# A change to a kernel

A Trainium2 kernel in Tile. Each change is traced through the code before it is run; then its result is given, and at the end why.

## The inputs

The reference program's inputs, by name, type and shape:

~~~text
x: float32 [8, 256, 256]
ctx_1024: float32 [8, 77, 256]
fside_BxS2_0: float32 [8, 77]
mask_BxS2_bk0: bool [8, 77]
g_xattn: float32 [4]
g_ffn: float32 [4]
L0_xattn_Wq: float32 [256, 256]
L0_xattn_bq: float32 [256]
L0_xattn_Wk: float32 [256, 256]
L0_xattn_bk: float32 [256]
L0_xattn_Wv: float32 [256, 256]
L0_xattn_bv: float32 [256]
L0_ffn_gate_w: float32 [8, 256]
L0_ffn_gate_bias: float32 [8]
L0_ffn_w1: float32 [8, 256, 256]
L0_ffn_w3: float32 [8, 256, 256]
L0_ffn_w2: float32 [8, 256, 256]
L0_ffn_sw1: float32 [512, 256]
L0_ffn_sw3: float32 [512, 256]
L0_ffn_sw2: float32 [256, 512]
L1_xattn_Wq: float32 [256, 256]
L1_xattn_Wk: float32 [256, 256]
L1_xattn_Wv: float32 [256, 256]
L1_xattn_Wo: float32 [256, 256]
L1_ffn_centroids: float32 [8, 256]
L1_ffn_ln_g: float32 [8, 256]
L1_ffn_ln_b: float32 [8, 256]
L1_ffn_w1: float32 [8, 256, 1024]
L1_ffn_b1: float32 [8, 1024]
L1_ffn_w2: float32 [8, 1024, 256]
L1_ffn_b2: float32 [8, 256]
L2_xattn_ln_x_g: float32 [256]
L2_xattn_ln_x_b: float32 [256]
L2_xattn_ln_l_g: float32 [256]
L2_xattn_ln_l_b: float32 [256]
L2_xattn_q_gamma: float32 [64]
L2_xattn_k_gamma: float32 [64]
L2_xattn_W_q: float32 [256, 256]
L2_xattn_W_kv: float32 [256, 512]
L2_xattn_W_out: float32 [256, 256]
L2_xattn_b_out: float32 [256]
L2_ffn_Ws1: float32 [256, 128]
L2_ffn_Ws2: float32 [128, 256]
L2_ffn_W1: float32 [8, 256, 128]
L2_ffn_W2: float32 [8, 128, 256]
L2_ffn_Wr: float32 [256, 8]
L3_xattn_Wq: float32 [256, 256]
L3_xattn_bq: float32 [256]
L3_xattn_Wkv: float32 [256, 512]
L3_xattn_bkv: float32 [512]
L3_xattn_Wp: float32 [256, 256]
L3_xattn_bp: float32 [256]
L3_ffn_Wg: float32 [256, 8]
L3_ffn_bg: float32 [8]
L3_ffn_We: float32 [8, 256, 256]
L3_ffn_be: float32 [8, 256]
~~~

## The kernel

This version passes the check below. Parts that the changes do not touch are left out, as marked.

~~~python
from contextlib import ExitStack
import concourse.bass as bass
import concourse.tile as tile
from concourse import mybir
from concourse.masks import make_identity
from concourse._compat import with_exitstack
F32 = mybir.dt.float32
F32R = mybir.dt.float32r
BF16 = mybir.dt.bfloat16
I32 = mybir.dt.int32
AF = mybir.ActivationFunctionType
ALU = mybir.AluOpType
AX = mybir.AxisListType
P = 128
B, S, S2, D = 8, 256, 77, 256
NT = B * S // P
E = 8
EPS = 1e-5
NEG = -3.0e38
# ... lines 20 to 29 stand in the diff
    ("L0_bq", 2), ("L0_bk", 2), ("L2_xg", 2), ("L2_xb", 2), ("L2_lg", 2), ("L2_lb", 2),
    ("L3_bq", 2), ("L3_bk", 2),
):
    COLS[_name] = _n
    _n += _w
NCOLS = _n
ROWS = {}
_n = 0
for _name, _w in (
    ("g", 8), ("L0_gbias", 8), ("L3_bg", 8), ("L0_bv", 256), ("L2_bout", 256), ("L2_qg", 64),
    ("L2_kg", 64), ("L3_bv", 256), ("L3_bp", 256), ("fill", NT), ("page", 2 * E * E),
    ("first", TILES2), ("wrap", NB - 1),
):
    ROWS[_name] = (_n, _n + _w)
# ... lines 44 to 52 stand in the diff
    extra = list(extra)
    works = iter(works)
    more = True
    turn = 0
    while more or live or extra:
        if more and turn % every == 0:
            new = next(works, None)
            if new is None:
                more = False
            else:
                new = new if isinstance(new, list) else [new]
                live[:0] = new[:1]
                live += new[1:]
        turn += 1
        for w in list(live):
            if next(w, "end") == "end":
                live.remove(w)
        for w in list(extra):
            if next(w, "end") == "end":
                extra.remove(w)
def once(ready, work):
# ... lines 74 to 76 left out
def f32(ap):
    return ap.bitcast(F32)
@with_exitstack
def tile_gated_blocks(ctx: ExitStack, tc: tile.TileContext, a, out):
    nc = tc.nc
    const = ctx.enter_context(tc.tile_pool(name="const", bufs=1))
    act = ctx.enter_context(tc.tile_pool(name="act", bufs=1))
    small = ctx.enter_context(tc.tile_pool(name="small", bufs=4))
    dram = ctx.enter_context(tc.tile_pool(name="dram", bufs=1, space=bass.MemoryType.DRAM))
    ps2 = ctx.enter_context(tc.tile_pool(name="ps2", bufs=3, space=bass.MemoryType.PSUM))
    ps1 = ctx.enter_context(tc.tile_pool(name="ps1", bufs=5, space=bass.MemoryType.PSUM))
    def score_bank(name):
        return ps2.tile([P, 512], F32, tag="score", name=name)
    def one_bank(name):
        return ps1.tile([P, 512], F32, tag="one", name=name)
    def T(tag, shape, name, dt=F32):
        return act.tile(shape, dt, tag=tag, bufs=BUFS[tag], name=name)
# ... lines 94 to 98 left out
    rows = const.tile([P, NROWS], F32, tag="rows", name="rows")
# ... lines 100 to 102 left out
    def after(ins, earlier, why):
        tc.add_manual_dep(
            ins, earlier.name,
            mybir.DependencyInfo(mybir.DependencyClass.Sync, mybir.DependencyReason.DATA),
            reason=why,
        )
    def weights(src, name):
# ... lines 110 to 112 left out
    ident = const.tile([P, P], F32, tag="ident", name="ident")
    make_identity(nc, ident)
    identr = const.tile([P, P], F32R, tag="identr", name="identr")
# ... lines 116 to 122 left out
    ones = const.tile([P, P], BF16, tag="ones", name="ones")
# ... lines 124 to 141 left out
    head8 = blocks(8, 16, "head8")
    head4 = const.tile([P, 4], F32, tag="head4", name="head4")
# ... lines 144 to 147 left out
    def row(name, n=P):
        lo, hi = ROWS[name]
# ... lines 150 to 154 left out
    def lower(dst, src, high):
        nc.vector.tensor_tensor(dst, src, f32(high), ALU.subtract)
    def mm3(o, pairs, last=True):
        n = len(pairs)
        for i, ((lh, ll), (rh, rl)) in enumerate(pairs):
            nc.tensor.matmul(o, lh, rh, start=(i == 0), stop=False)
            nc.tensor.matmul(o, lh, rl, start=False, stop=False)
            nc.tensor.matmul(o, ll, rh, start=False, stop=last and i == n - 1)
# ... lines 163 to 165 left out
    def normalize(src, dst, n, name, np_=P, twice=None, by_act=True, also=None):
        mv = small.tile([P, 8, 2], F32, tag="mv", name=f"mv{name}")
        for j in range(n):
            st = small.tile([P, 6], F32, tag="st", name=f"st{name}_{j}")
# ... lines 170 to 172 left out
        last = []
# ... lines 174 to 207 left out
        xn = T(tag, [P, 2, D], f"xn_{name}_{b}")
        last = normalize(lambda j: x[2 * b + j], lambda j: xn[:, j, :], 2, f"{name}_{b}")
        return xn, last[-1]
    def transposed(src, name):
        pt = one_bank(f"pt_{name}").rearrange("p (c q) -> p c q", c=2)
# ... lines 213 to 218 left out
    def two_parts(pt, name, tags=("xTh", "xTl")):
# ... lines 220 to 225 left out
        src = a[f"wattn{layer}"]
        n = src.shape[2]
        st = weights(src.rearrange("p c n -> p (c n)"), f"wst{layer}")
# ... lines 229 to 231 left out
        if layer in (1, 3):
# ... lines 233 to 243 left out
        st = T(tags[0], shape, f"cxs_{name}")
# ... lines 245 to 251 left out
        half = B * S2 // 2
# ... lines 253 to 264 left out
    def normed_out(t, av, heads, w, gate, name):
        hd = D // heads
        avv = av[:, : heads * (hd + 1)].rearrange("p (h d) -> p h d", d=hd + 1)
        rec = small.tile([P, 16, 1], F32, tag="rec", name=f"rec_{name}_{t}")
        nc.vector.reciprocal(rec[:, :heads, :], avv[:, :, hd : hd + 1])
        o = T("o", [P, D], f"o_{name}_{t}")
        nc.vector.tensor_tensor(
            o.rearrange("p (h d) -> p h d", d=hd),
            avv[:, :, :hd],
            rec[:, :heads, :].to_broadcast([P, heads, hd]),
            ALU.mult,
        )
        yield
        po = one_bank(f"po_{name}_{t}")[:, :D].rearrange("p (c q) -> p c q", c=2)
        for c in range(2):
            nc.tensor.transpose(po[:, c, :], o[:, c * P : (c + 1) * P], ident)
        oh = T("oTh", [P, 2, P], f"oTh_{name}_{t}", F32R)
        ol = T("oTl", [P, 2, P], f"oTl_{name}_{t}", F32R)
        nc.scalar.copy(oh, po)
        lower(ol, po, oh)
        yield
        py = one_bank(f"py_{name}_{t}")
        mm3(py[:, :D], list(zip(chunks((oh, ol), 0, P), chunks(w, 768, 1024))))
        add_scaled(t, py[:, :D], gate)
    def attention0(extra):
        w = attn_weights(0)
        gate = th[:, 0:1]
# ... lines 292 to 304 left out
        done = set()
        def work(b, got):
            qT = got["q"]
            ps = one_bank(f"s_L0_{b}")
            psv = ps[:, : 2 * S2].rearrange("p (j k) -> p j k", k=S2)
# ... lines 310 to 319 left out
            first = nc.vector.tensor_reduce(m[:, :2, :], psv, AX.X, ALU.max).ins
            if not cleared:
                clear(first)
            sp = T("sp", [P, 2, S2], f"sp_L0_{b}")
# ... lines 324 to 328 left out
            pT = T("pT", [S2, 2 * P], f"pT_L0_{b}")
            nc.scalar.activation(pT, pt[:S2, : 2 * P], AF.Exp)
            yield
            for j in range(2):
                t = 2 * b + j
                av = one_bank(f"av_L0_{t}")
# ... lines 335 to 343 left out
        def prepare(b, got):
            xn, _ = norm_seq(b, "A0")
            yield
            xT = two_parts(transposed(xn, f"A0_{b}"), f"A0_{b}")
            yield
            qT = got["q"] = T("a", [P, 2, 256], f"qT_L0_{b}")
            pq = one_bank(f"pq_L0_{b}").rearrange("p (c q) -> p c q", c=2)
            for c in range(2):
                mm3(pq[:, c, :], list(zip(chunks(w, c * P, (c + 1) * P), chunks(xT, 0, 256))))
                nc.vector.tensor_scalar(qT[:, c, :], pq[:, c, :], col("L0_bq", c), None, ALU.add)
        def works():
            got = [{} for _ in range(B)]
            for n in range(B + 2):
                yield ([work(n - 2, got[n - 2])] if n > 1 else []) + (
                    [prepare(n, got[n])] if n < B else []
                )
        skewed(works(), 2, extra(done))
    def key_biases():
        src = T("b", [2, B * S2], "fside")
        nc.sync.dma_start(out=src, in_=a["fside"].partition_broadcast(2))
        kb = T("b", [2, B * S2], "kb", F32R)
        part = T("b", [2, B * S2], "fside_hi")
        nc.vector.tensor_copy(kb, src)
# ... lines 367 to 379 stand in the diff
        n = B * 8 * 34
        vp = R[:, :n].rearrange("p (b g d) -> p b g d", b=B, d=34)
        vr = R[:, n : 2 * n].rearrange("p (b h d) -> p b h d", b=B, d=17)
        nc.gpsimd.memset(R[:, :n], 0.0)
        nc.gpsimd.memset(vp[:K0, :, :, 16:17], 1.0)
        nc.gpsimd.memset(vp[K0:, :, :, 33:34], 1.0)
        mask16 = last8[: 8 * K1].unsqueeze(1).to_broadcast([8 * K1, 2, 8])
        nc.gpsimd.memset(R[:, n : 2 * n], 0.0)
        def put_keys(c, cs, pk):
            h, l = (k[:, c, cs] for k in khl)
            if kbias is None:
                nc.scalar.copy(h, pk)
                lower(l, pk, h)
            else:
                nc.scalar.activation(h, pk, AF.Identity, bias=col(kbias, c))
                nc.vector.scalar_tensor_tensor(
                    l, pk, col(kbias, c), f32(h), ALU.add, ALU.subtract
# ... lines 397 to 402 stand in the diff
            mm3(pv[:, :D], list(zip(chunks(cx, 0, P), chunks(w, 512, 768))))
            mm3(pv[: 8 * K1, D:], list(zip(chunks(cx, P, CD), chunks(w, 512, 768))))
            pvp = pv[:, :D].rearrange("p (g i d) -> p g i d", i=2, d=16)
            pvr = pv[: 8 * K1, D:].rearrange("p (h d) -> p h d", d=16)
            if vbias is None:
                for i in range(2):
                    s = slice(K0 * i, K0 * (i + 1))
                    nc.scalar.copy(vp[s, b, :, 17 * i : 17 * i + 16], pvp[s, :, i, :])
            else:
                vb = row(vbias).rearrange("p (g i d) -> p g i d", i=2, d=16)
                for i in range(2):
                    s = slice(K0 * i, K0 * (i + 1))
                    nc.vector.tensor_tensor(
                        vp[s, b, :, 17 * i : 17 * i + 16], pvp[s, :, i, :], vb[s, :, i, :], ALU.add
                    )
                nc.vector.tensor_tensor(
                    pv[: 8 * K1, D:], pv[: 8 * K1, D:], row(vbias, 8 * K1), ALU.add
                )
            nc.vector.tensor_tensor(
                vr[: 8 * K1, b, :, :16].rearrange("p (c h) d -> p c h d", c=2),
                pvr.rearrange("p (c h) d -> p c h d", c=2),
                mask16.unsqueeze(3).to_broadcast([8 * K1, 2, 8, 16]), ALU.mult,
            )
            nc.gpsimd.tensor_copy(
                vr[: 8 * K1, b, :, 16:17].rearrange("p (c h) d -> p c h d", c=2),
# ... lines 428 to 507 stand in the diff
            xn, normed[b] = norm_seq(b, f"A{layer}")
# ... lines 509 to 522 stand in the diff
            q = got["q"] = (
                T("qh", [P, 2, 256], f"qh_{L}_{b}", F32R),
                T("ql", [P, 2, 256], f"ql_{L}_{b}", F32R),
            )
            pq = one_bank(f"pq_{L}_{b}").rearrange("p (c q) -> p c q", c=2)
            for c in range(2):
                mm3(pq[:, c, :], list(zip(chunks(w, c * P, (c + 1) * P), chunks(xT, 0, 256))))
            if qbias is None:
                nc.scalar.copy(q[0], pq)
                lower(q[1], pq, q[0])
            else:
                for c in range(2):
                    nc.scalar.activation(
                        q[0][:, c, :], pq[:, c, :], AF.Identity, bias=qbias[:, c : c + 1]
                    )
                    nc.vector.scalar_tensor_tensor(
# ... lines 539 to 555 stand in the diff
            nc.gpsimd.tensor_tensor(
                ss[:np_, i : i + 16], ss[:np_, i : i + 16], half_down[:np_, :], ALU.pow
            )
    def attention2():
        w = attn_weights(2)
        gate = th[:, 2:3]
        bout = row("L2_bout")
        nc.vector.tensor_scalar(bout, bout, gate, None, ALU.mult)
# ... lines 564 to 570 stand in the diff
        vc = R[:S2, B * D : B * D + B * 260].rearrange("p (b h d) -> p b h d", b=B, d=65)
        cx = T("w", [S2, B, D], "cx")
        nc.sync.dma_start(out=cx, in_=a["ctx"])
        normalize(lambda b: cx[:, b, :], lambda b: cx[:, b, :], B, "cx", S2, by_act=False)
# ... lines 575 to 577 left out
        half = B * S2 // 2
        for c in range(2):
            for n in range(2):
                pt = one_bank(f"pt_cx_{c}_{n}")
                for i in range(4):
                    nc.tensor.transpose(
                        pt[:, i * S2 : (i + 1) * S2],
                        cx[:, 4 * n + i, c * P : (c + 1) * P],
                        ident[:S2, :S2],
                    )
                nc.scalar.activation(
                    cxT[:, c, n * half : (n + 1) * half], pt[:, :half],
# ... lines 590 to 615 left out
        nk = S + S2
        done = set()
        away = []
        def prepare(b, got, fetch):
            fetch(b, normed.get(b - 2))
            yield
            xn = T("xn", [P, 2, D], f"xn_A2_{b}")
# ... lines 623 to 659 left out
            nc.vector.tensor_tensor(
                qk.rearrange("p j (h d) -> p (j h) d", d=64),
                qk.rearrange("p j (h d) -> p (j h) d", d=64),
                ss.rearrange("p j h -> p (j h)").unsqueeze(2).to_broadcast([P, 16, 64]), ALU.mult,
            )
            k = qk[:, :, D:].rearrange("p j (h d) -> p j h d", d=64)
            nc.gpsimd.tensor_tensor(
                k, k, gam.unsqueeze(1).to_broadcast([P, 2, 4, 64]), ALU.mult
            )
            qs = T("b", [P, 2, 4, P], f"qs_{b}", F32R)
            kh = T("a", [P, 2, 4, P], f"kh_{b}", F32R)
            kl = T("kdl", [P, 2, 256], f"kl_{b}", F32R)
            qv = qk[:, :, :D].rearrange("p j (g i d) -> p j g i d", i=2, d=64)
            qsv = qs.rearrange("p j (g i) d -> p j g i d", i=2)
            for i in range(2):
                hi = qsv[:, :, :, i, 64 * i : 64 * i + 64]
                nc.scalar.copy(hi, qv[:, :, :, i, :])
                nc.vector.tensor_tensor(
                    qsv[:, :, :, i, 64 - 64 * i : 128 - 64 * i], qv[:, :, :, i, :], f32(hi),
                    ALU.subtract,
                )
            for i in range(2):
                nc.scalar.copy(kh[:, :, :, 64 * i : 64 * i + 64], k)
# ... lines 683 to 689 stand in the diff
                nc.scalar.copy(ckh[:, :, 64 * i : 64 * i + 64], kb)
            nc.vector.tensor_tensor(
                ckl.rearrange("p (h d) -> p h d", d=64), kb, f32(ckh[:, :, :64]), ALU.subtract
            )
            yield
            qT = T("a", [P, 4, 256], f"qT_L2_{b}", F32R)
            for g in range(2):
                pt = one_bank(f"ptq_L2_{b}_{g}").bitcast(F32R)
                for i in range(2):
                    for j in range(2):
                        nc.tensor.transpose(
                            pt[:, i * 256 + j * P : i * 256 + (j + 1) * P],
                            qs[:, j, 2 * g + i, :], identr,
                        )
                nc.scalar.copy(
# ... lines 705 to 707 left out
            kth = T("kdh", [P, 4, nk + 1], f"kth_{b}", F32R)
            ktl = T("kdl", [P, 2, nk + 1], f"ktl_{b}", F32R)
            for h in range(6):
                pt = one_bank(f"ptk_L2_{b}_{h}").bitcast(F32R)
                i = h % 2
                for j in range(2):
                    src = kh[:, j, h, :] if h < 4 else kl[:, j, i * P : (i + 1) * P]
                    nc.tensor.transpose(pt[:, j * P : (j + 1) * P], src, identr)
                src = ckh[:, h, :] if h < 4 else ckl[:, i * P : (i + 1) * P]
                nc.tensor.transpose(pt[:, S : nk + 1], src, identr[: S2 + 1, : S2 + 1])
                nc.scalar.copy(kth[:, h, :] if h < 4 else ktl[:, i, :], f32(pt[:, : nk + 1]))
            got["a"] = qT, kth, ktl, vl
# ... lines 720 to 726 stand in the diff
                    h = 2 * c + i
                    ps = score_bank(f"s_L2_{t}_{h}")
                    r = slice(64 * i, 64 * i + 64)
                    q = qT[:, h, j * P : (j + 1) * P]
                    nc.tensor.matmul(ps[:, : nk + 1], q, kth[:, h, :], start=True, stop=False)
                    nc.tensor.matmul(
                        ps[:, : nk + 1], q[r], ktl[r, c, :], start=False, stop=True
                    )
                    nc.vector.tensor_tensor(
                        ps[:, S:nk], ps[:, S:nk], away[0][:, b, :], ALU.add
                    )
                    nc.vector.tensor_reduce(m[:, h, :], ps[:, :nk], AX.X, ALU.max)
                    nc.vector.tensor_scalar(
# ... lines 740 to 746 stand in the diff
                for h in range(4):
                    nc.tensor.transpose(
# ... lines 749 to 755 stand in the diff
            av = one_bank(f"av_L2_{t}")
            for h in range(4):
# ... lines 758 to 764 stand in the diff
                    )
                if h == 1:
                    yield
            yield from normed_out(t, av, 4, w, gate, "L2")
            done.add(t)
        normed = {}
        def works(fetch):
            got = [{} for _ in range(B)]
            for n in range(B + 2):
                new = [prepare(n, got[n], fetch)] if n < B else []
                yield ([work(2 * n - 4, got[n - 2])] if n > 1 else []) + new
                yield [work(2 * n - 3, got[n - 2])] if n > 1 else []
        def run(fetch, extra):
            kept = T("sp", [P, B, S2], "kept", mybir.dt.uint8)
            nc.sync.dma_start(
                out=kept.rearrange("p b k -> p (b k)"), in_=a["mask"].partition_broadcast(P)
            )
            away.append(T("w", [P, B, S2], "away"))
            nc.vector.tensor_scalar(away[0], kept, 1.0, -NEG, ALU.subtract, ALU.mult)
            skewed(works(fetch), 2, extra(done))
        return run
    def rt(name, n=E, nt=TB, bufs=None):
        tag = "route" if n == E else "gate" if name.startswith("gate") else "route1"
        bufs = {"route": 14, "gate": 2 * NB, "route1": 10}[tag]
        return small.tile([P, nt, n], F32, tag=tag, bufs=bufs, name=name)
# ... lines 790 to 816 left out
    def two_best(s, name):
        best1, hot1 = first_best(s, f"{name}_1")
        rest = rt(f"rest_{name}", nt=s.shape[1])
# ... lines 820 to 834 left out
    class Slots:
        def __init__(self, ntiles, name):
            self.n, self.name = ntiles, name
            self.hb = small.tile([P, NT, E], BF16, tag="hb", bufs=1, name=f"hb_{name}")
            self.has = small.tile([P, NB + 1, E], F32, tag="has", bufs=1, name=f"has_{name}")
# ... lines 840 to 844 left out
            self.new = small.tile([P, NB, E], F32, tag="new", bufs=1, name=f"new_{name}")
# ... lines 846 to 938 left out
    class Places:
# ... lines 940 to 975 left out
        def gather(self, b, pos, behind):
            n = min(self.n, (b // 2 + 1) * TB * len(pos[0]) + E - 1)
            for k in range(len(pos[0])):
                for t in (2 * b, 2 * b + 1):
                    ins = nc.gpsimd.indirect_dma_start(
# ... lines 981 to 990 left out
                    if behind is not None:
                        tc.add_manual_dep(
# ... lines 993 to 996 left out
                            reason="earlier sequences come first",
                        )
        def run(self, pos, eid, srcs, work, late=False):
            def works():
                for i in range(self.n):
                    if i % 4 == 0:
                        n = min(4, self.n - i)
                        xt = self.tiles(i, n)
                        yt = T("sp", [P, 4, D], f"yt_{self.name}_{i}")
                    e = nc.sync.value_load(eid[0:1, i : i + 1], min_val=0, max_val=E - 1)
                    w = [
                        weights(src[bass.ds(e, 1), :, :].rearrange("o p f -> p (o f)"),
                                f"w{k}_{self.name}_{i}")
                        for k, src in enumerate(srcs)
                    ]
                    one = self.one(work, i, xt[:, i % 4, :], w, e, yt, i % 4, n, i - i % 4)
                    yield [iter(()), one] if late else one
            skewed(works())
            return lambda b, behind=None: self.gather(b, pos, behind)
        def one(self, work, i, xt, w, e, yt, j, n, i0):
# ... lines 1017 to 1033 left out
    def halves_of_two(name):
        both = [
# ... lines 1036 to 1040 left out
        return lambda b: both[b // 4][:, b % 4]
    def when_done(done, k):
        return lambda: all(t in done for t in range(k * TB, (k + 1) * TB))
    def gates_of(hots, scores, scale, name):
        gates = []
        for c, hot in enumerate(hots):
# ... lines 1047 to 1049 left out
            nc.vector.tensor_reduce(g, prod, AX.X, ALU.add)
            nc.vector.tensor_scalar(g, g, scale, None, ALU.mult)
            gates.append(g)
        return gates
    def routes(route, done, first=()):
        def each():
            yield from first
            for k in range(NB):
                yield from once(when_done(done, k), route(k))
        return [each()]
    def shareds(shared, got):
        for b in range(B):
# ... lines 1062 to 1078 stand in the diff
        got = [{} for _ in range(B)]
        normed = []
        def route(k):
            if not normed:
                normed.append(halves_of_two("F0"))
            xns = []
            logits = rt(f"logits0_{k}", nt=TB)
            for b in (2 * k, 2 * k + 1):
                xn = normed[0](b)
                normalize(lambda j: x[2 * b + j], lambda j: xn[:, j, :D], 2, f"F0_{b}")
                xns.append(xn)
                yield
                pt = transposed(xn, f"F0_{b}")
                xT = plain_features(pt, f"F0_{b}")
                got[b]["x"] = two_parts(pt, f"F0_{b}", ("fTh", "fTl"))
# ... lines 1094 to 1141 left out
        def extra(done):
            return routes(route, done, shared_weights()) + [shareds(shared, got)]
        def run(before):
            eid = slots.experts()
            attend = before()
            fetch = places.run(pos, eid, [a["w0"]], work)
            return lambda extra: attend(fetch, extra)
        def work(name, pt, w, e, y, gate):
            xT = plain_tokens(pt, name)
            yield
            w = w[0]
            w13 = w[:, :1024].rearrange("p (i c f) -> p i c f", i=2, c=2)
            w2 = w[:, 1024:1536].rearrange("p (f d) -> p f d", d=D)
            pu = one_bank(f"pu_{name}")
            puv = pu.rearrange("p (i f q) -> p i f q", i=2, f=2)
            for i in range(2):
                for f in range(2):
                    for dc in range(2):
                        nc.tensor.matmul(
                            puv[:, i, f, :], w13[:, i, dc, f * P : (f + 1) * P], xT[:, dc, :],
                            start=(dc == 0), stop=(dc == 1),
                        )
            h = T("oTl", [P, 2, P], f"h_{name}")
            nc.scalar.activation(h, puv[:, 0], AF.Silu)
            nc.vector.tensor_tensor(h, h, puv[:, 1], ALU.mult)
            yield
            py = one_bank(f"py_{name}")
            for f in range(2):
                nc.tensor.matmul(
                    py[:, :D], h[:, f, :], w2[:, f, :], start=(f == 0), stop=(f == 1)
                )
            nc.vector.tensor_scalar(y, py[:, :D], gate, None, ALU.mult)
# ... lines 1174 to 1190 left out
        places = Places(TILES1, "F1")
# ... lines 1192 to 1223 left out
        def extra(done):
            return routes(route, done)
# ... lines 1226 to 1267 left out
    def experts2():
# ... lines 1269 to 1279 left out
        places = Places(TILES1, "F2")
        slots = Slots(TILES1, "F2")
        pos = []
        got = [{} for _ in range(B)]
# ... lines 1284 to 1348 left out
        def extra(done):
            return routes(route, done, shared_weights()) + [shareds(shared, got)]
        def run(before):
            eid = slots.experts()
            attend = before()
            fetch = places.run(pos, eid, [a["w2"]], work)
            return lambda extra: attend(fetch, extra)
        def work(name, pt, w, e, y, gate):
            xT = plain_tokens(pt, name)
            yield
            w = w[0]
            pu = one_bank(f"pu_{name}")
            for dc in range(2):
                nc.tensor.matmul(
                    pu[:, :P], w[:, dc * P : (dc + 1) * P], xT[:, dc, :],
                    start=(dc == 0), stop=(dc == 1),
                )
            h = T("oTl", [P, P], f"h_{name}")
            square_relu(h, pu[:, :P])
            yield
            py = one_bank(f"py_{name}")
            nc.tensor.matmul(py[:, :D], h, w[:, 256:512], start=True, stop=True)
            nc.vector.tensor_scalar(y, py[:, :D], gate, None, ALU.mult)
        return extra, run
    def experts3():
        tg = th[:, 7:8]
        w3 = []
        def split_weights(c):
            wh = T("w", [P, 2048], f"w3h_{c}", F32R)
            wl = T("w", [P, 2048], f"w3l_{c}", F32R)
            for lo in (0, 1024):
                st = T("a", [P, 1024], f"w3_{c}_{lo}")
# ... lines 1381 to 1385 left out
        def work(b):
            name = f"F3_{b}"
            xn, _ = norm_seq(b, "F3", "a")
# ... lines 1389 to 1424 left out
        def extra(done):
            def pipeline():
                for c in range(2):
                    yield from split_weights(c)
                live = []
                b, turn = 0, 4
                while b < B or live:
                    if b < B and turn >= 4 and {2 * b, 2 * b + 1} <= done:
                        live.append(work(b))
                        b += 1
                        turn = 0
                    turn += 1
                    for w in list(live):
                        if next(w, "end") == "end":
                            live.remove(w)
                    yield
            return [pipeline()]
        return extra
    for t in range(2, NT):
        nc.scalar.dma_start(out=x[t], in_=x_in[t])
    gatew = const.tile([P, 4, 2, E], F32, tag="gatew", name="gatew")
    nc.scalar.dma_start(out=gatew, in_=a["gatew"])
    ebias = const.tile([E, D], F32, tag="ebias", name="ebias")
    nc.scalar.dma_start(out=ebias, in_=a["ebias"])
    scratch = [
        dram.tile([TILES2 * P, n], F32, tag=f"scratch{i}", name=f"scratch{i}")
# ... lines 1451 to 1456 stand in the diff
        cleared.append(
            nc.sync.dma_start(
                out=scratch[0].rearrange("(n p) d -> p n d", p=P),
                in_=zeros.unsqueeze(1).to_broadcast([P, TILES2, D + 1]),
# ... lines 1461 to 1466 stand in the diff
        bq = const.tile([P, 2], F32, tag="bq", name="bq3")
        bq_in = cols[:, COLS["L3_bq"] : COLS["L3_bq"] + 2]
        nc.vector.tensor_scalar(bq, bq_in, 0.25, None, ALU.mult)
        return attention16(3, th[:, 3:4], "L3_bk", "L3_bv", bq, None, bp)
    extra, run = experts0()
    attention0(extra)
    attend = run(lambda: attention16(1, th[:, 1:2], None, None, None, key_biases(), None))
    extra, run = experts1()
    attend(extra)
    attend = run(attention2)
    extra, run = experts2()
    attend(extra)
    attend = run(layer3)
    attend(experts3())
def _layout(i):
    import numpy as np
    def split(w):
        return w.reshape(-1, P, w.shape[-1]).transpose(1, 0, 2)
    def flat(*ws):
        return np.concatenate([split(w).reshape(P, -1) for w in ws], axis=1)
    def features(v):
        return v.reshape(-1, P).T
    a = {}
    a["x"] = i["x"]
    ctx = i["ctx_1024"]
# ... lines 1492 to 1499 stand in the diff
    bkv = i["L3_xattn_bkv"].reshape(16, 2, 16)
    for layer, ws in enumerate(
        (
            (i["L0_xattn_Wq"].T, i["L0_xattn_Wk"].T, i["L0_xattn_Wv"].T),
            tuple(i[f"L1_xattn_W{n}"].T for n in "qkvo"),
            (i["L2_xattn_W_q"], i["L2_xattn_W_kv"], i["L2_xattn_W_out"]),
            (
                i["L3_xattn_Wq"], kv[:, :, 0].reshape(D, D), kv[:, :, 1].reshape(D, D),
# ... lines 1508 to 1510 left out
    ):
        a[f"wattn{layer}"] = split(np.concatenate(ws, axis=1))
    a["gatew"] = np.stack(
# ... lines 1514 to 1519 left out
        axis=1,
# ... lines 1521 to 1529 left out
    a["w1"] = np.stack(
        [
            np.concatenate(
# ... lines 1533 to 1536 left out
                axis=1,
# ... lines 1538 to 1557 left out
    rows = {
# ... lines 1559 to 1568 left out
        "page": P * np.concatenate(
            [np.triu(np.ones((E, E), np.float32), 1), np.tril(np.ones((E, E), np.float32), -1)],
            axis=1,
# ... lines 1572 to 1596 left out
~~~

## The check

Each version is built for the chip and then run in the instruction-level simulator with its race detector on. The run must end, and the outputs must be finite and agree with the reference within bounds. A version can fail by a data race, a semaphore race, a deadlock, NaN or inf, wrong values, a read of memory that it has not written, or a refusal by the build. The simulator fills memory that was never written with NaN and refuses most reads of bytes that still belong to an earlier tile. Tile gives a tile its slot at its first write; tiles of one tag take their slots in the order in which the code first writes them, while other ready work may be reordered; a deadlock over slots is found when the kernel is built. The race detector takes semaphore waits and drains, with what follows from them, as order. Queue order serves between TensorE's matmuls and transposes, except in the row-tile case below; on another engine it does not order a compute instruction's write after an earlier compute instruction's read, whatever the distance. It also counts as data races, when nothing orders them, two engines on one PSUM bank and 32-partition quadrant, reads included; two matmuls from different row tiles of one tiling mode into one bank and quadrant; and two Pool instructions in which different Q7 cores both read or both write the same 16 partitions, the cores being counted from each operand's start partition. A wait on an engine's compute instruction covers its earlier compute instructions. Most reads of SBUF or PSUM bytes last written under another tensor's name are refused, padding included.

## Change 1, to the kernel above

~~~diff
--- before.py
+++ after.py
@@ -20,10 +20,12 @@
 K0 = 64
 K1 = S2 - K0
 CD = 2 * K0 + 8 * K1
+KR = 70
 TILES1 = NT + E - 1
 TILES2 = 2 * NT + E - 1
 NB = 4
 TB = NT // NB
+LEAD = 7
 COLS = {}
 _n = 0
 for _name, _w in (
@@ -44,9 +46,9 @@
     _n += _w
 NROWS = _n
 BUFS = {
-    "fTh": 2, "fTl": 2, "fx": 1, "xn": 2, "xTh": 2, "xTl": 2, "qh": 2, "ql": 2, "kdh": 2, "kdl": 2, "sp": 2, "pT": 2,
+    "fTh": 2, "fTl": 2, "fx": 1, "xn": 2, "xTh": 1, "xTl": 1, "qh": 2, "ql": 2, "kdh": 2, "kdl": 2, "sp": 2, "pT": 2,
     "a": 2, "b": 3, "w": 4, "wah": 1, "wal": 1, "R": 1, "o": 2, "oTh": 2, "oTl": 2,
-    "kb": 2,
+    "kb": 2, "QS": 2,
 }
 def skewed(works, every=1, extra=()):
     live = []
@@ -367,13 +369,11 @@
         nc.vector.tensor_scalar(part, f32(kb), ident[:2, 0:1], None, ALU.mult)
         nc.vector.tensor_tensor(src, src, f32(kb), ALU.subtract)
         nc.vector.scalar_tensor_tensor(kb, src, ident[:2, 1:2], part, ALU.mult, ALU.add)
-        both = const.tile([2, P], F32R, tag="both", name="both")
-        nc.vector.tensor_copy(both, ones[:2])
-        return both, kb
+        return kb
     def attention16(layer, gate, kbias, vbias, qbias, key_bias, out_bias):
         L = f"L{layer}"
         w = attn_weights(layer)
-        R = T("R", [P, 6144], f"R_{L}")
+        R = T("R", [P, 4352], f"R_{L}")
         khl = [
             T("b", [P, 2, B * S2], f"k{i}_{L}", F32R) for i in range(2)
         ]
@@ -397,6 +397,33 @@
                 )
         tags = ("pT", "sp", "kdh")
         context_keys(w, tags, put_keys, L)
+        stored = []
+        for part, k in enumerate(khl):
+            for i in range(4):
+                for r in range(2):
+                    lo = 32 * part + 16 * r
+                    src = f32(k[32 * i + 16 * r : 32 * i + 16 * r + 16])
+                    dst = keys[0][lo : lo + 16, 2 * i : 2 * i + 2, :, r, :]
+                    stored.append(
+                        nc.sync.dma_start(
+                            out=dst.rearrange("p c b k -> p (c b) k"), in_=src.rearrange("p c (b k) -> p (c b) k", k=S2)
+                        ).ins
+                    )
+        if key_bias is not None:
+            rows_ = keys[0][64:66]
+            src = f32(key_bias).rearrange("p (b k) -> p b k", k=S2)
+            two = [nc.sync.dma_start(out=rows_[:, 0, :, r, :], in_=src).ins for r in range(2)]
+            rows_ = rows_.rearrange("p u b r k -> p u (b r k)")
+            rest = nc.sync.dma_start(
+                out=rows_[:, 1:, :], in_=rows_[:, 0:1, :].to_broadcast([2, 7, B * 2 * S2])
+            ).ins
+            for ins in two:
+                after(rest, ins, "what it copies")
+            stored += two + [rest]
+        for i, ins in enumerate(stored):
+            if i:
+                tc.declare_no_dep(ins, group=f"stored_{L}", reason="places differ")
+            tc.add_to_no_dep_group(f"stored_{L}", ins)
         for b in range(B):
             cx = context_parts(a["ctxd"][b], [P, 2, CD], tags, f"{L}_{b}")
             pv = one_bank(f"pv_{L}_{b}")
@@ -428,80 +455,102 @@
                 mask16.unsqueeze(3),
             )
         done = set()
-        def block_keys(b):
-            kd = []
-            for tag, k in zip(("kdh", "kdl"), khl):
-                d = T(tag, [P, 2, 4, S2], f"{tag}_{L}_{b}", F32R)
-                nc.gpsimd.tensor_tensor(
-                    d,
-                    f32(k[:, :, b * S2 : (b + 1) * S2]).unsqueeze(2).to_broadcast([P, 2, 4, S2]),
-                    head4.unsqueeze(1).unsqueeze(3).to_broadcast([P, 2, 4, S2]),
-                    ALU.mult,
-                )
-                kd.append(d.rearrange("p c h k -> p c (h k)"))
-            return kd
-        def work(t, got):
-            q, kd = got["q"], got["kd"]
-            b, j = t // 2, t % 2
-            sp = T("sp", [P, 16 * S2], f"sp_{L}_{t}")
-            first = sp[:, : 16 * K0].rearrange("p (h k) -> p h k", k=K0)
-            last = sp[:, 16 * K0 :].rearrange("p (h k) -> p h k", k=K1)
-            m = small.tile([P, 16, 1], F32, tag="m", name=f"m_{L}_{t}")
+        ones_row = const.tile([2, 256], F32R, tag="one", name=f"one{layer}")
+        nc.vector.tensor_scalar(
+            ones_row, rows[:2, :256], 0.0, 0.0 if key_bias is None else 1.0, ALU.mult, ALU.add
+        )
+        def work(b, got):
+            qh, ql = got["q"]
+            qs, ks, kl = got["s"]
+            m = small.tile([P, 2, 2, 8], F32, tag="m2", bufs=2, name=f"m_{L}_{b}")
+            mm = small.tile([P, 2, 2, 16], F32R, tag="mm", bufs=2, name=f"mm_{L}_{b}")
+            n = 96 if key_bias is None else 98
+            for j in range(2):
+                for u0 in (0, 3, 6):
+                    nu = min(3, 8 - u0)
+                    ps = score_bank(f"s_{L}_{b}_{j}_{u0}")[:, : nu * 2 * S2]
+                    for u in range(nu):
+                        nc.tensor.matmul(
+                            ps[:, u * 2 * S2 : (u + 1) * 2 * S2],
+                            qs[:n, u0 + u, j * P : (j + 1) * P],
+                            ks[:n, u0 + u, :],
+                            start=True, stop=True,
+                        )
+                    nc.vector.tensor_reduce(
+                        m[:, j, :, u0 : u0 + nu].rearrange("p r u -> p u r"),
+                        ps.rearrange("p (u r k) -> p u r k", r=2, k=S2), AX.X, ALU.max,
+                    )
+                yield
+            mv = m.rearrange("p j r u -> p j (r u)")
+            nc.vector.tensor_copy(mm[:, :, 0, :], mv)
+            lower(mm[:, :, 1, :], mv, mm[:, :, 0, :])
+            yield
+            pm = one_bank(f"pm_{L}_{b}").bitcast(F32R)
+            for j in range(2):
+                nc.tensor.transpose(
+                    pm[:32, j * P : (j + 1) * P], mm[:, j].rearrange("p i h -> p (i h)"), identr
+                )
+            mT = T("kb", [32, 256], f"mT_{L}_{b}", F32R)
+            nc.scalar.copy(mT, f32(pm[:32, :256]))
+            nc.scalar.dma_start(out=f32(qs[98:102]), in_=f32(mT))
+            yield
+            pl = T("sp", [8 * K1, 2, 256], f"pl_{L}_{b}")
+            ps = score_bank(f"sl_{L}_{b}")
             for c in range(2):
-                for h in range(2):
-                    ps = score_bank(f"s_{L}_{t}_{c}_{h}")[:, : 4 * S2]
-                    r = slice(h * 64, (h + 1) * 64)
-                    mm3(
-                        ps,
-                        [(tuple(p[r, c, j * P : (j + 1) * P] for p in q),
-                          tuple(k[r, c, :] for k in kd))],
-                        last=key_bias is None,
-                    )
-                    if key_bias is not None:
-                        nc.tensor.matmul(ps, key_bias[0], got["kb"], start=False, stop=True)
-                    psv = ps.rearrange("p (h k) -> p h k", k=S2)
-                    hs = slice(8 * c + 4 * h, 8 * c + 4 * h + 4)
-                    nc.vector.tensor_reduce(m[:, hs, :], psv, AX.X, ALU.max)
-                    nc.vector.tensor_tensor(
-                        first[:, hs, :], psv[:, :, :K0], m[:, hs, :].to_broadcast([P, 4, K0]),
-                        ALU.subtract,
-                    )
-                    nc.vector.tensor_tensor(
-                        last[:, hs, :], psv[:, :, K0:], m[:, hs, :].to_broadcast([P, 4, K1]),
-                        ALU.subtract,
-                    )
+                p = ps[: 8 * K1, 256 * c : 256 * (c + 1)]
+                nc.tensor.matmul(p, kl[:, 0, c, :], qh[:, c, :], start=True, stop=False)
+                nc.tensor.matmul(p, kl[:, 0, c, :], ql[:, c, :], start=False, stop=False)
+                nc.tensor.matmul(p, kl[:, 1, c, :], qh[:, c, :], start=False, stop=False)
+                if key_bias is not None:
+                    nc.tensor.matmul(p, got["kb"], ones_row, start=False, stop=False)
+                nc.tensor.matmul(p, less[:, c, :], mT, start=False, stop=True)
+            nc.scalar.activation(pl.rearrange("p c q -> p (c q)"), ps[: 8 * K1, :], AF.Exp)
+            yield
+            av = [one_bank(f"av_{L}_{2 * b + j}") for j in range(2)]
+            for half in range(2):
+                pT = T("pT", [P, 4, 256], f"pT_{L}_{b}_{half}")
+                for i in range(2):
+                    u0 = 4 * half + 2 * i
+                    ps = score_bank(f"st_{L}_{b}_{u0}")
+                    for u in range(2):
+                        nc.tensor.matmul(
+                            ps[:, 256 * u : 256 * (u + 1)], ks[: KR + 32, u0 + u, K1 : K1 + P],
+                            qs[: KR + 32, u0 + u, :], start=True, stop=True,
+                        )
+                    nc.scalar.activation(
+                        pT[:, 2 * i : 2 * i + 2, :].rearrange("p u q -> p (u q)"), ps, AF.Exp
+                    )
+                if half == 0:
+                    for j in range(2):
+                        for c in range(2):
+                            nc.tensor.matmul(
+                                av[j][:, 136 * c : 136 * (c + 1)],
+                                pl[:, c, j * P : (j + 1) * P],
+                                vr[: 8 * K1, b, 8 * c : 8 * c + 8, :].rearrange("p h d -> p (h d)"),
+                                start=True, stop=True,
+                            )
                 yield
-            pT = T("pT", [P, 10, P], f"pT_{L}_{t}")
-            for g in range(3):
-                n = 4 if g < 2 else 2
-                k = P if g < 2 else 8 * K1
-                pt = one_bank(f"spt_{L}_{t}_{g}")
-                for i in range(n):
-                    lo = 512 * g + i * k
-                    nc.tensor.transpose(pt[:k, i * P : (i + 1) * P], sp[:, lo : lo + k], ident)
-                nc.scalar.activation(
-                    pT[:k, 4 * g : 4 * g + n, :].rearrange("p h q -> p (h q)"),
-                    pt[:k, : n * P], AF.Exp,
-                )
-                if g != 1:
+                for j in range(2):
+                    for i in range(4):
+                        u = 4 * half + i
+                        g = 4 * (u % 2) + u // 2
+                        nc.tensor.matmul(
+                            av[j][:, 34 * g : 34 * (g + 1)], pT[:, i, j * P : (j + 1) * P],
+                            vp[:, b, g, :], start=False, stop=True, skip_group_check=True,
+                        )
+                if half == 0:
                     yield
-            av = one_bank(f"av_{L}_{t}")
-            for c in range(2):
-                nc.tensor.matmul(
-                    av[:, 136 * c : 136 * (c + 1)],
-                    pT[: 8 * K1, 8 + c, :],
-                    vr[: 8 * K1, b, 8 * c : 8 * c + 8, :].rearrange("p h d -> p (h d)"),
-                    start=True, stop=True,
-                )
-                for g in range(4 * c, 4 * c + 4):
-                    nc.tensor.matmul(
-                        av[:, 34 * g : 34 * (g + 1)], pT[:, g, :], vp[:, b, g, :],
-                        start=False, stop=True, skip_group_check=True,
-                    )
-                if c == 0:
-                    yield
-            yield from normed_out(t, av, 16, w, gate, L)
-            done.add(t)
+            yield
+            outs = [normed_out(2 * b + j, av[j], 16, w, gate, L) for j in range(2)]
+            for o in outs:
+                next(o)
+            yield
+            for o in outs:
+                next(o)
+            yield
+            for j, o in enumerate(outs):
+                next(o, None)
+                done.add(2 * b + j)
         def prepare(b, got, fetch):
             fetch(b, normed.get(b - 2))
             yield
@@ -509,14 +558,6 @@
             if out_bias is not None:
                 for t in (2 * b, 2 * b + 1):
                     nc.gpsimd.tensor_tensor(x[t], x[t], out_bias, ALU.add)
-            got["kd"] = block_keys(b)
-            if key_bias is not None:
-                kb = got["kb"] = T("kb", [2, 4 * S2], f"kb_{L}_{b}", F32R)
-                nc.gpsimd.tensor_copy(
-                    kb.rearrange("p (h k) -> p h k", k=S2),
-                    f32(key_bias[1][:, b * S2 : (b + 1) * S2]).unsqueeze(1)
-                    .to_broadcast([2, 4, S2]),
-                )
             yield
             xT = two_parts(transposed(xn, f"A{layer}_{b}"), f"A{layer}_{b}")
             yield
@@ -539,17 +580,62 @@
                         q[1][:, c, :], pq[:, c, :], qbias[:, c : c + 1], f32(q[0][:, c, :]),
                         ALU.add, ALU.subtract,
                     )
+            kept = dram.tile([4, 2, 32, 2, 256], F32, tag=f"q{b}", name=f"qd_{L}_{b}")
+            for part in range(2):
+                nc.sync.dma_start(
+                    out=kept.rearrange("i k r c n -> k i r c n")[1 - part], in_=f32(q[part])
+                )
+            yield
+            qs = T("QS", [KR + 32, 8, 256], f"qs_{L}_{b}", F32R)
+            ks = T("kdh", [KR + 32, 8, 2 * S2], f"ks_{L}_{b}", F32R)
+            for dst, src in (((32, 32 + KR), (0, KR)), ((0, 32), (0, 32))):
+                ins = nc.sync.dma_start(
+                    out=f32(ks[dst[0] : dst[1]]),
+                    in_=keys[0][src[0] : src[1], :, b].rearrange("p u r k -> p u (r k)"),
+                ).ins
+                for w_ in stored:
+                    after(ins, w_, "all keys are stored")
+            qd = kept.rearrange("i k r c n -> (k r) i c n")
+            qv = f32(qs).rearrange("p (i c) n -> p i c n", c=2)
+            nc.sync.dma_start(out=qv[:64], in_=qd)
+            nc.sync.dma_start(out=qv[64:96], in_=qd[32:])
+            nc.sync.dma_start(
+                out=f32(qs[96:98]), in_=f32(ones_row).unsqueeze(1).to_broadcast([2, 8, 256])
+            )
+            kl = T("kdl", [P, 2, 2, 8 * K1], f"kl_{L}_{b}", F32R)
+            if key_bias is not None:
+                kb = got["kb"] = small.tile(
+                    [2, 8 * K1], F32R, tag="kbl", bufs=2, name=f"kb_{L}_{b}"
+                )
+            for r in range(2):
+                lasts = slice(b * S2 + K0 * r, b * S2 + K0 * r + K1)
+                for part, k in enumerate(khl):
+                    nc.gpsimd.tensor_tensor(
+                        kl[:, part].rearrange("p c (i r k) -> p c i r k", r=2, k=K1)[:, :, :, r],
+                        f32(k[:, :, lasts]).unsqueeze(2).to_broadcast([P, 2, 4, K1]),
+                        head8.rearrange("p (i r) -> p i r", r=2)[:, :, r].unsqueeze(1)
+                        .unsqueeze(3).to_broadcast([P, 2, 4, K1]), ALU.mult,
+                    )
+                if key_bias is not None:
+                    nc.gpsimd.tensor_copy(
+                        kb.rearrange("p (i r k) -> p i r k", r=2, k=K1)[:, :, r],
+                        f32(key_bias[:, lasts]).unsqueeze(1).to_broadcast([2, 4, K1]),
+                    )
+            got["s"] = qs, ks, kl
         normed = {}
         def works(fetch):
             got = [{} for _ in range(B)]
-            yield [prepare(0, got[0], fetch)]
-            yield []
-            for b in range(B):
-                yield [work(2 * b, got[b])] + [
-                    prepare(b + 1, g, fetch) for g in got[b + 1 : b + 2]
-                ]
-                yield [work(2 * b + 1, got[b])]
-        return lambda fetch, extra: skewed(works(fetch), 2, extra(done))
+            for r in range(LEAD + 4 * B):
+                n = r - LEAD
+                new = []
+                if n >= 0 and n % 4 == 0:
+                    new.append(work(n // 4, got[n // 4]))
+                else:
+                    new.append(iter(()))
+                if r % 4 == 0 and r // 4 < B:
+                    new.append(prepare(r // 4, got[r // 4], fetch))
+                yield new
+        return lambda fetch, extra: skewed(works(fetch), 1, extra(done))
     def rms_scales(ss, np_, n):
         nc.gpsimd.tensor_scalar(ss[:np_, :n], ss[:np_, :n], 1.0 / 64.0, 1e-16, ALU.mult, ALU.max)
         for i in range(0, n, 16):
@@ -564,7 +650,7 @@
         gam = const.tile([P, 1, 64], F32, tag="gam", name="gam")
         nc.vector.tensor_tensor(gam[:, 0, :], row("L2_qg"), row("L2_kg"), ALU.mult)
         nc.vector.tensor_scalar(gam, gam, 0.125, None, ALU.mult)
-        R = T("R", [P, 6144], "R_L2")
+        R = T("R", [P, 4352], "R_L2")
         kcz = R[: S2 + 1, : B * D].rearrange("p (b d) -> p b d", b=B)
         nc.gpsimd.memset(kcz[64:], 0.0)
         kc = kcz[:S2]
@@ -683,7 +769,7 @@
             nc.vector.tensor_tensor(
                 kl.rearrange("p j (h d) -> p j h d", d=64), k, f32(kh[:, :, :, :64]), ALU.subtract
             )
-            ckh = T("oTh", [S2 + 1, 4, P], f"ckh_{b}", F32R)
+            ckh = T("sp", [S2 + 1, 4, P], f"ckh_{b}", F32R)
             ckl = T("oTl", [S2 + 1, 256], f"ckl_{b}", F32R)
             kb = kcz[:, b, :].rearrange("p (h d) -> p h d", d=64)
             for i in range(2):
@@ -720,7 +806,7 @@
         def work(t, got):
             qT, kth, ktl, vl = got["a"]
             b, j = t // 2, t % 2
-            sp = T("sp", [P, 4, nk], f"sp_L2_{t}")
+            sp = T("QS", [P, 4, nk], f"sp_L2_{t}")
             m = small.tile([P, 16, 1], F32, tag="m", name=f"m_L2_{t}")
             for c in range(2):
                 for i in range(2):
@@ -740,7 +826,7 @@
                         sp[:, h, :], ps[:, :nk], m[:, h, :], None, ALU.subtract
                     )
                 yield
-            pT = T("pT", [P, 3, 4, P], f"pT_L2_{t}")
+            pTs = [T("pT", [P, 2, 4, P], f"pT_L2_{t}"), T("sp", [S2, 1, 4, P], f"pTc_L2_{t}")]
             parts = ((0, P), (P, P), (S, S2))
             for ck, (k0, kn) in enumerate(parts):
                 pt = one_bank(f"spt_L2_{t}_{ck}")
@@ -749,7 +835,7 @@
                         pt[:kn, h * P : (h + 1) * P], sp[:, h, k0 : k0 + kn], ident
                     )
                 nc.scalar.activation(
-                    pT[:kn, ck].rearrange("p h q -> p (h q)"), pt[:kn, :], AF.Exp
+                    pTs[ck // 2][:kn, ck % 2].rearrange("p h q -> p (h q)"), pt[:kn, :], AF.Exp
                 )
                 if ck:
                     yield
@@ -758,7 +844,7 @@
                 for ck, (k0, kn) in enumerate(parts):
                     nc.tensor.matmul(
                         av[:, h * 65 : (h + 1) * 65],
-                        pT[:kn, ck, h, :],
+                        pTs[ck // 2][:kn, ck % 2, h, :],
                         vc[:, b, h, :] if ck == 2 else vl[:, ck, h, :],
                         start=(ck == 0),
                         stop=(ck == 2),
@@ -1062,17 +1148,21 @@
             yield from once(lambda: "x" in got[b], shared(b))
     def experts0():
         tg = th[:, 4:5]
-        ws = T("R", [P, 6144], "w0s", F32R)
-        wsh, wsl = ws[:, :3072], ws[:, 3072:]
+        ws = (T("R", [P, 4096], "w0s", F32R), T("QS", [P, 2048], "w0sl", F32R))
+        wsh = ws[0][:, :3072]
         def shared_weights():
             for lo, hi in ((0, 2048), (2048, 3072)):
                 st = weights(a["w0s"][:, lo:hi], f"w0s_{lo}")
                 nc.scalar.copy(wsh[:, lo:hi], st[:, : hi - lo])
-                lower(wsl[:, lo:hi], st[:, : hi - lo], wsh[:, lo:hi])
+                lower(
+                    ws[0][:, 3072:] if lo else ws[1], st[:, : hi - lo], wsh[:, lo:hi]
+                )
                 yield
-        def part(lo, hi, c):
-            return [p[:, lo:hi].rearrange("p (c f) -> p c f", c=c) for p in (wsh, wsl)]
-        w1, w3, w2 = part(0, 1024, 2), part(1024, 2048, 2), part(2048, 3072, 4)
+        def part(h, l, c):
+            return [p.rearrange("p (c f) -> p c f", c=c) for p in (h, l)]
+        w1 = part(wsh[:, :1024], ws[1][:, :1024], 2)
+        w3 = part(wsh[:, 1024:2048], ws[1][:, 1024:], 2)
+        w2 = part(wsh[:, 2048:], ws[0][:, 3072:], 4)
         places = Places(TILES2, "F0")
         slots = Slots(TILES2, "F0")
         pos = []
@@ -1451,6 +1541,11 @@
         for i, n in enumerate((D + 1, D))
     ]
     cleared = []
+    keys = []
+    less = const.tile([32, 2, 8 * K1], F32R, tag="less", name="less")
+    raw = T("kb", [32, 2, 8 * K1], "less_raw")
+    nc.scalar.dma_start(out=raw, in_=a["less"])
+    nc.vector.tensor_copy(less, raw)
     def clear(first):
         zeros = T("kb", [P, D + 1], "zeros")
         nc.gpsimd.memset(zeros, 0.0)
@@ -1461,6 +1556,17 @@
             ).ins
         )
         after(cleared[0], first, "not before the weights and the context")
+        keys.append(dram.tile([KR, 8, B, 2, S2], F32, tag="keys", name="keys"))
+        ins = nc.sync.dma_start(
+            out=keys[0][:64].rearrange("p u b r k -> p (u b) (r k)"),
+            in_=zeros[:64, : 2 * S2].unsqueeze(1).to_broadcast([64, 8 * B, 2 * S2]),
+        ).ins
+        after(ins, first, "not before the weights and the context")
+        ins = nc.sync.dma_start(
+            out=keys[0][66:].rearrange("p u b r k -> p (u b) (r k)"),
+            in_=a["heads"].unsqueeze(1).to_broadcast([4, 8 * B, 2 * S2]),
+        ).ins
+        after(ins, first, "not before the weights and the context")
     def layer3():
         bp = row("L3_bp")
         nc.vector.tensor_scalar(bp, bp, th[:, 3:4], None, ALU.mult)
@@ -1492,8 +1598,18 @@
     a["ctx"] = ctx.transpose(1, 0, 2)
     a["ctxT"] = split(ctx.reshape(B * S2, D).T)
     cT = ctx.transpose(0, 2, 1)
-    cT = np.concatenate([cT[:, :, :K0]] * 2 + [cT[:, :, K0:]] * 8, axis=2)
+    cT = np.concatenate(
+        [cT[:, :, K1:], cT[:, :, :K0]] + [cT[:, :, :K1], cT[:, :, K0:]] * 4, axis=2
+    )
     a["ctxd"] = np.stack([split(c) for c in cT])
+    heads = np.zeros((2, 2, 2, S2), np.float32)
+    less = np.zeros((2, 2, 8, 2, 8, K1), np.float32)
+    for r in range(2):
+        heads[:, r, r] = -1.0
+        for u in range(8):
+            less[:, r, u, u % 2, 2 * (u // 2) + r] = -1.0
+    a["heads"] = heads.reshape(4, 2 * S2)
+    a["less"] = less.reshape(32, 2, 8 * K1)
     a["mask"] = i["mask_BxS2_bk0"].reshape(-1)
     a["fside"] = i["fside_BxS2_0"].reshape(-1)
     kv = i["L3_xattn_Wkv"].reshape(D, 16, 2, 16)
~~~

### Trace

1. Diff, in order.
 - Constants: `KR = 70`, `LEAD = 7`. `BUFS`: xTh and xTl go 2 to 1, new "QS" has 2.
 - `key_biases` returns only `kb`. R shrinks from 6144 to 4352 columns.
 - New DMAs store keys into the DRAM tile `keys`, with a no-dep group.
 - `work` becomes per sequence: scores from `qs`/`ks`, transposed maxima `mT`, last keys `pl`, transposed exponentials `pT`, two `av` banks.
 - `prepare` sends q through DRAM `kept` and builds `qs`, `ks`, `kl`. `works` gets a new schedule.
 - Layer 2: `ckh` moves to tag sp, sp to QS, pT is split in two.
 - `experts0`: shared weights split over R and QS.
 - Setup: `less`, the clearing of `keys`, the `heads` rows. Host layout: `ctxd`, `heads`, `less`.

2. Does R still hold its views? n = 8·8·34 = 2176, and 2n = 4352 exactly. Layer 2 ends at 8·256 + 8·260 = 4128. `w0s` needs 4096 in R and 2048 in QS; the low parts are 2048 in `ws[1]` and 1024 at `ws[0][:, 3072:]`. All fit.

3. Do the key rows match the query rows? `keys` rows are 0:32 high, 32:64 low, 64:66 bias, 66:70 heads. The first `ks` copy puts them at rows 32:102, the second puts high again at 0:32. `kept[... 1 - part]` makes k=0 the low q and k=1 the high q. So `qs` rows 0:32 are low q, 32:64 high, and 64:96 (`qd[32:]`) high. The products are kh·ql, kh·qh, kl·qh, as `mm3` forms them.

4. Head order: feature row 32i+16r+d of column c belongs to head 8c+2i+r, stored at u=2i+c and half r. The q view `(i c)` has the same u. Features of the other r meet the zeros stored by the clear. `mT` rows are (part, r, u), and `qs[98:102]` takes 32 rows as 4 by 8, so row 98+2·part+r holds u. `heads` is -1 at matching r, and `less[:, r, u, u % 2, 2 * (u // 2) + r]` points at the same head. The indices close.

5. Which keys does each side use? Columns `K1 : K1 + P` are 13..140: r=0 gives keys 13..76, r=1 keys 0..63. `ctxd` begins with `cT[:, :, K1:], cT[:, :, :K0]`, the same order. The last keys are 0..12 for r=0 and 64..76 for r=1, matching `lasts` and the alternating context columns. Each head covers all 77 keys once, 64 through `vp` and 13 through `vr`.

6. Is anything unwritten read? Rows 0:64 of `keys` are zeroed, 66:70 come from `a["heads"]`, and 64:66 are written in layer 1, where `key_bias` exists. Layer 3 reads those rows, finite, against `ones_row` of 0.0. `qs` rows 0:64, 64:96, 96:98 and 98:102 are all written before the 102-row product. `less` is copied from `raw` at setup.

7. Does the key store race? Stored DMAs write different places; `rest` reads what `two` write, and `after(rest, ins, ...)` orders it. Each `ks` load has `after` on every stored DMA. How the group treats earlier accesses is builder code not printed; nothing visible breaks.

8. Slots: `work` holds two "one" banks in `av` and takes po and py banks one after another among five. "b" holds `kb` and two `khl` in three slots. QS has two slots, with one `qs` per sequence in flight, each released after its last score product. `normed_out` yields twice, so three `next` rounds finish it. No cycle shows. Space: QS adds 16384 bytes; R, pT, xTh and xTl give back 7168, 2432 and 4096, sp and others about 3.6 KiB, against some 3.4 KiB of new small tiles. Growth is near 2.4 KiB and the total cannot be formed from the printed lines.

9. The `pl` bank: c=0 runs its whole group, including `less`, with `stop=True`, before c=1 begins with `start=True` on columns 256:512. Clearing bits then costs nothing, as no more is added to c=0. The K=2 and K=32 products both start at partition 0, so they are in one row tile. In the score banks each matmul is complete alone. These close.

10. The `av` bank is different, since later matmuls add to it. For half 0 the new loop issues, for each j, c=0 then c=1:
 `av[j][:, 136 * c : 136 * (c + 1)], ... start=True, stop=True`.
 Then come `av[j][:, 34 * g : 34 * (g + 1)], ... start=False`. Does the second start spoil the first? The Trainium skill's PSUM page says a first matmul clears the written bits of the whole 2 KiB bank on the quadrants it writes, whatever columns it writes, and that a matmul without the flag overwrites where the bit is clear.

11. By hand for j=0. c=0 writes columns 0:136 and sets their bits. c=1 writes 136:272, clears every bit of the bank, and sets only 136:272. Data at 0:136 remain, bits clear. u=0 gives g=0, columns 0:34: bits clear, so the product overwrites. u=2 gives g=1, 34:68, overwritten; u=4 and u=6 give g=2 and g=3 likewise. u=1 gives g=4, 136:170: bit set, adds correctly. The same happens for j=1 and every b.

12. Could an old order have hidden this? The removed code ran c=0's start, then g 0..3, and only then c=1's start, so clearing came after the additions. The new order puts both starts first. TensorE matmuls run in program order, so no schedule escapes it.

13. Effect: each of g 0..3 holds two heads, so heads 0..7 lose their 13 last keys, in numerator and in the sum column alike. `rec` stays finite and positive for ordinary scores, so the average is over 64 of 77 keys. Layers 1 and 3 both do this on all tokens. That is far beyond the rounding that the high and low splitting protects.

14. Forecast: the layouts, DRAM ordering and slots close as far as the lines print. The lost bits in `av` are certain on every schedule and raise no error, so the run should end with finite outputs that disagree with the reference.

Verdict before the run: it gives wrong values (chance of passing: 6 in 100).

### Result

The version produced NaN or inf.

~~~text
NonfiniteError: keys_359 has 17248 nan elements, 100%
~~~

## Trying a fix

The message names `keys` and 17248 elements. The key-bias copy `rest` moves 2 rows · 7 · 1232 = 17248, with 1232 = B·2·S2 = 8·2·77. Its source, `rows_[:, 0:1, :]`, is written only by `two`; the clear stops at row 64 and `heads` starts at 66. All NaN means neither write had landed. `after(rest, ins, ...)` asks for that order, but `stored` carries `rest` into the loop, whose `declare_no_dep` likely drops its edges to `two`, members of the same group. The reason "places differ" is untrue of a copy that reads them. The repair must keep `rest` outside the group, yet in `stored` for the `ks` loads: 16 stores and `two` make 18. The separate `av` fault of steps 10 and 11 is mended too.

~~~diff
--- before.py
+++ after.py
@@ -421,5 +421,5 @@
                 after(rest, ins, "what it copies")
             stored += two + [rest]
-        for i, ins in enumerate(stored):
+        for i, ins in enumerate(stored[:18]):
             if i:
                 tc.declare_no_dep(ins, group=f"stored_{L}", reason="places differ")
@@ -528,5 +528,5 @@
                                 pl[:, c, j * P : (j + 1) * P],
                                 vr[: 8 * K1, b, 8 * c : 8 * c + 8, :].rearrange("p h d -> p (h d)"),
-                                start=True, stop=True,
+                                start=(c == 0), stop=True, skip_group_check=True,
                             )
                 yield
~~~

With `rest` outside the group its edges to both members of `two` stand, so it copies finite biases; layer 3 has 16 stores, which the slice leaves whole. In `av` only c=0 clears the bank: c=1 finds clear bits and overwrites, and all later products add. No space changes, and the extra order points backwards, so no cycle arises. The main risk is a fault hidden behind the NaN, such as a race around the remaining group or the DRAM round trip of q. Chance of passing: 66 in 100.

The patched version passed the check.

The patched version passed, which bears out that `rest`, as a copy that reads what `two` write, could not stand in one group with them; it was not run on a chip. The code of `declare_no_dep` is not printed. Both hunks ran together, so the `av` hunk is not proven alone; only the first hunk touches the order of the DMAs, so the end of the NaN rests on it. The patch cures the fault and keeps the 18 other stores free of each other. It gives up any overlap of `rest` with the key stores that tracking now orders. The literal 18 could go if the loop stood before `rest` joins `stored`.

## Why change 1 failed

Unless something else orders the pair, no member of a no-dependency group may read or write bytes that another member writes. A chip could be harmed too: the Trainium skill's DMA page says a DMA reading what an earlier one wrote may see stale data, even on one queue, without a wait on its semaphore. Before the change the biases stayed in SBUF, copied per sequence by `nc.gpsimd.tensor_copy` under Tile's own tracking, with no group declared.

The trace in hindsight. Step 7 went wrong. It said that "`after(rest, ins, ...)` orders it" and left the group's effect as unprinted, although the next lines declare those very DMAs independent. The trace saw that `rest` reads what `two` write, but never set this against the group's claim that "places differ". Step 6 likewise took rows 64:66 as written "in layer 1" without asking when.

Steps 10 to 13 found a separate fault that stands by the PSUM page. The failing run stopped before any comparison of values, so its effect was never seen in a run. Step 14 repeated step 7's error in saying that the DRAM ordering closes, and so its forecast of finite outputs failed.

To carry over. When a change declares a group of DMAs free of dependencies, check every pair in it for a read or a write of another member's destination that nothing else orders; a manual edge between members should not be assumed to survive the declaration.
